# A change to a kernel

A Trainium2 kernel in Tile. Each change is traced through the code before it is run; then its result is given, and at the end why.

## The inputs

From the reference program:

~~~python
kernel_name = 'mk_adj_resnorm_d4_adj_128_9e183b'
~~~

The reference program's inputs, by name, type and shape:

~~~text
x: float32 [2708, 128]
adj: float32 [2708, 2708]
L0_gnn_W1: float32 [128, 128]
L0_gnn_b1: float32 [128]
L0_gnn_W2: float32 [128, 128]
L0_gnn_b2: float32 [128]
L1_gnn_W: float32 [128, 128]
L1_gnn_a: float32 [1, 256]
L2_gnn_W: float32 [128, 128]
L2_gnn_b: float32 [128]
L3_gnn_W: float32 [128, 256]
L3_gnn_b: float32 [128]
~~~

## The kernel

This version passes the check below. Parts that the changes do not touch are left out, as marked.

~~~python
from contextlib import ExitStack
import concourse.bass as bass
import concourse.tile as tile
from concourse import mybir
from concourse.masks import make_identity
from concourse._compat import with_exitstack
F32 = mybir.dt.float32
U32 = mybir.dt.uint32
I32 = mybir.dt.int32
BF16 = mybir.dt.bfloat16
AF = mybir.ActivationFunctionType
ALU = mybir.AluOpType
AX = mybir.AxisListType
P = 128
CW = 512
RES = 6
TOPK = 4
BJ = 62
KC = 126
# ... lines 20 to 25 left out
class Due:
    def __init__(self):
        self.n, self.work = 0, []
    def at(self, n, f, *args):
        self.work.append((n, len(self.work), f, args))
        self.work.sort(key=lambda w: w[:2])
# ... lines 32 to 56 left out
):
    nc = tc.nc
    N, D = x.shape
    assert D == P
    T = (N + P - 1) // P
# ... lines 62 to 64 left out
    C = len(starts)
    assert N - starts[-1] <= CW
    FULL = N // P
    LAST = N - FULL * P
    S = T - RES
    NB = (N + BJ - 1) // BJ
    NCH = NB // CH
    NQ = NB // 2
    assert NB == NCH * CH == NQ * 2 and NCH >= 8 and 2 * NCH <= 32 and NB * 2 <= P
    HALF = N // 2
    pw = [min(P, N - t * P) for t in range(T)]
# ... lines 76 to 82 left out
    chunk_tiles = [range(a // P, (a + w + P - 1) // P) for a, w in zip(starts, cw)]
    const = ctx.enter_context(tc.tile_pool(name="const", bufs=1))
    big = ctx.enter_context(tc.tile_pool(name="big", bufs=1))
    stream = ctx.enter_context(tc.tile_pool(name="stream", bufs=3))
    small = ctx.enter_context(tc.tile_pool(name="small", bufs=3))
    psum = ExitStack()
    acc_pool = psum.enter_context(tc.tile_pool(name="acc", bufs=6, space=bass.MemoryType.PSUM))
    mis_pool = psum.enter_context(tc.tile_pool(name="mis", bufs=2, space=bass.MemoryType.PSUM))
    dram = ctx.enter_context(tc.tile_pool(name="dram", bufs=1, space=bass.MemoryType.DRAM))
    def acc_tile():
        return acc_pool.tile([P, CW], F32, tag="acc", name="acc")
    def mis_tile():
        return mis_pool.tile([P, CW], F32, tag="mis", name="mis")
# ... lines 96 to 98 left out
    for _ in range(3):
        strip = stream.tile([P, N], F32, tag="strip", name="strip")
        nc.gpsimd.memset(strip, 0.0)
    xs = big.tile([P, T, D], F32, tag="xs", name="xs")
    if LAST:
        nc.gpsimd.memset(xs[:, FULL, :], 0.0)
    def load_x(ts):
        t0, t1 = ts[0], min(ts[-1] + 1, FULL)
        nc.sync.dma_start(xs[:, t0:t1, :], x[t0 * P : t1 * P, :].rearrange("(t p) d -> p t d", p=P))
        if t1 <= ts[-1]:
            nc.sync.dma_start(xs[:LAST, FULL, :], x[FULL * P :, :])
    ident = const.tile([P, P], F32, tag="ident", name="ident")
# ... lines 111 to 118 left out
        return load_const(bass.AP(tensor=src.tensor, offset=src.offset, ap=[[0, P], [1, cols]]), cols, name)
    hT = big.tile([P, N], F32, tag="hT", name="hT")
# ... lines 121 to 128 left out
        s = pool.tile([P, 4, CW], F32, tag="strip", name="part")
# ... lines 130 to 134 left out
    def spread(rows, engine=None):
        for g in range(1, GROUPS):
            (engine or nc.scalar.copy)(rows[few(g)], rows[few(0)])
    def by_panels(weights, done, tick=None, ready=(), first=None, behind=None):
        ready = list(ready)
        accs = {}
        def product(c, i, src, w):
            lhsT = weights(i)[few(c) if i == FULL else slice(None)]
            start = c not in accs
            if start:
                accs[c] = acc_tile()
            stop = tick is None and i == (FULL if c % GROUPS == 0 else FULL - 1)
            nc.tensor.matmul(accs[c][: lhsT.shape[-1], :w], lhsT=lhsT, rhs=src, start=start, stop=stop)
        for c in range(C):
            w = cw[c]
            for i in [*(first if first and c == 0 else range(FULL)), *([FULL] if c % GROUPS == 0 else [])]:
# ... lines 151 to 157 left out
                if i < S:
                    if i % 4 == 0:
                        if ready:
                            part = ready.pop(0)
                        elif behind is not None:
                            with tc.issue_after(behind):
                                part = load_panel(i // 4, c)
                            behind = None
                        else:
                            part = load_panel(i // 4, c)
# ... lines 168 to 196 left out
        t0, t1 = ts[0], ts[-1] + 1
# ... lines 198 to 200 left out
    def add_bias(b):
        nc.vector.tensor_add(xs, xs, b[:, None, :].to_broadcast([P, T, D]))
    def normalize(ts, xs):
        t0, t1 = ts[0], ts[-1] + 1
# ... lines 205 to 215 left out
    def linear(t, wgt):
        po = mis_tile()
        nc.tensor.matmul(po[: pw[t], :D], lhsT=hT[:, t * P : t * P + pw[t]], rhs=wgt, start=True, stop=True)
        return po
    deg = const.tile([P, T], F32, tag="deg", name="deg")
# ... lines 221 to 224 left out
    att1 = ctx.enter_context(tc.tile_pool(name="att1", bufs=1))
    rr = att1.tile([P, T], F32, tag="rr", name="rr")
    cc = att1.tile([P, T], F32, tag="cc", name="cc")
    e_r = att1.tile([P, T], F32, tag="e_r", name="e_r")
    f_r = att1.tile([P, T], F32, tag="f_r", name="f_r")
    f_out = att1.tile([P, T], F32, tag="f_out", name="f_out")
    csort = att1.tile([P, NQ], F32, tag="csort", name="csort")
    g_col = att1.tile([P, NQ], F32, tag="g_col", name="g_col")
    g_inv = att1.tile([P, NQ], F32, tag="g_inv", name="g_inv")
    cnt_max = att1.tile([P, 1], F32, tag="cnt_max", name="cnt_max")
    flag = att1.tile([P, 1], I32, tag="flag", name="flag")
    slot_e = att1.tile([P, NB], F32, tag="slot_e", name="slot_e")
    slot_f = att1.tile([P, NB], F32, tag="slot_f", name="slot_f")
    row_j = att1.tile([P, NQ], U32, tag="row_j", name="row_j")
    slot_i = [att1.tile([P, NB], U32, tag=f"slot_i{h}", name=f"slot_i{h}") for h in range(2)]
    def atile(shape, name, dt=F32):
        return att1.tile([P] + shape, dt, tag=name, name=name)
    iota_i = atile([P], "iota_i", I32)
    nc.gpsimd.iota(iota_i, pattern=[[1, P]], base=0, channel_multiplier=0)
    iota = atile([P], "iota")
    nc.vector.tensor_copy(iota, iota_i)
    node_i = atile([T], "node_i", I32)
    nc.gpsimd.iota(node_i, pattern=[[P, T]], base=0, channel_multiplier=1)
    node = atile([T], "node")
    nc.vector.tensor_copy(node, node_i)
    node_oob = atile([T], "node_oob")
    nc.vector.tensor_scalar_add(node_oob, node, -float(OOB))
    upper_b = atile([P], "upper_b", BF16)
    nc.gpsimd.memset(upper_b, 1.0)
    nc.gpsimd.affine_select(
        upper_b, upper_b, pattern=[[1, P]], compare_op=ALU.is_gt, fill=0.0, base=0, channel_multiplier=-1
    )
    not_before = atile([P], "not_before")
# ... lines 258 to 261 left out
    iota_b = atile([NB], "iota_b", BF16)
    nc.vector.tensor_copy(iota_b, iota[:, :NB])
    ones_b = atile([P], "ones_b", BF16)
    nc.vector.memset(ones_b, 1.0)
    ones_f = atile([P], "ones_f")
    nc.vector.memset(ones_f, 1.0)
    dead = atile([T], "dead")
    nc.vector.memset(dead, 0.0)
    if LAST:
        nc.vector.memset(dead[:, FULL : FULL + 1], 64.0)
        nc.vector.memset(dead[:LAST, FULL : FULL + 1], 0.0)
    after = atile([T], "after")
    for t in range(T):
# ... lines 275 to 280 stand in the diff
    sim = near_pool.tile([P, T, TOPK], F32, tag="sim", name="sim")
    y2_rows = dram.tile([N, D], F32, tag="y2_rows", name="y2_rows")
    xw_rows = dram.tile([N, D], F32, tag="xw_rows", name="xw_rows")
    with tc.tile_pool(name="knn", bufs=1) as knn:
        nsq = knn.tile([P, T], F32, tag="nsq", name="nsq")
        nsq3 = knn.tile([3, N], BF16, tag="nsq3", name="nsq3")
        ones3 = knn.tile([3, P], BF16, tag="ones3", name="ones3")
        nc.vector.memset(ones3, 1.0)
        zT = knn.tile([P, N], F32, tag="zT", name="zT")
# ... lines 290 to 295 stand in the diff
            for k, t in enumerate(ts):
                nc.tensor.matmul(
                    po[: pw[t], k * D : (k + 1) * D], lhsT=hT[:, t * P : t * P + pw[t]], rhs=w1_sb, start=True, stop=True
                )
            for k, t in enumerate(ts):
                p = pw[t]
                z = zs[t] = knn.tile([P, D], F32, tag="z", name="z", bufs=8)
                nc.vector.scalar_tensor_tensor(
                    z[:p], po[:p, k * D : (k + 1) * D], dinv[:p, t : t + 1], b1_sb[:p], op0=ALU.mult, op1=ALU.add
                )
                nc.vector.scalar_tensor_tensor(z[:p], z[:p], 0.1, z[:p], op0=ALU.mult, op1=ALU.max)
                junk = small.tile([P, D], F32, tag="junk", name="junk")
                nc.vector.scalar_tensor_tensor(
                    junk[:p], z[:p], -1.0, z[:p], op0=ALU.mult, op1=ALU.mult, accum_out=nsq[:p, t : t + 1]
                )
        def turn_z(c, ts):
            pt = mis_tile()
            for k, t in enumerate(ts):
                nc.tensor.transpose(pt[:, k * P : k * P + pw[t]], zs[t][: pw[t]], ident[: pw[t], : pw[t]])
            nc.scalar.copy(zT[:, cols[c]], pt[:, : cw[c]])
        def split_norms(c, ts):
            t0, w = ts[0], len(ts)
            parts = small.tile([P, 4, 3], F32, tag="parts", name="parts")
            rest = small.tile([P, 4], F32, tag="rest", name="rest")
            part_b = small.tile([P, 4], BF16, tag="part_b", name="part_b")
# ... lines 321 to 327 left out
        def turn_norms(c, ts, parts):
            ps = mis_tile()
            for t in ts:
                o = t * P - starts[c]
                nc.tensor.transpose(ps[:3, o : o + pw[t]], parts[: pw[t], t - ts[0], :], ident[: pw[t], : pw[t]])
            nc.scalar.copy(nsq3[:, cols[c]], ps[:3, : cw[c]])
        accs = [acc_tile() for _ in range(C)]
        def add(c, i, src, first=False, last=False):
# ... lines 336 to 338 left out
        due = Due()
        def add_group(c, g, part, last=False):
# ... lines 341 to 361 left out
        with (
            tc.tile_pool(name="load", bufs=4) as load,
            tc.tile_pool(name="degp", bufs=2) as degp,
            tc.manual_schedule(engines={nc.tensor.engine}),
        ):
            wait = None
            for c in range(C):
# ... lines 369 to 392 left out
                dps = mis_tile()
# ... lines 394 to 400 left out
                if t0 + full < t1:
                    nc.vector.tensor_copy(deg[:LAST, t0 + full : t1], dps[:LAST, full : full + 1])
                inv_sqrt(dinv[:, t0:t1], deg[:, t0:t1])
                scale_rows(y, xs, dinv, ts)
                if c == C - 1:
                    spread(y[:, FULL, :])
                wait = (c, c, parts[c] if c < G else None, c == C - 1)
                if c == C - 2:
# ... lines 409 to 415 left out
                    b2_sb = load_rows(b2, D, "b2")
# ... lines 417 to 421 left out
            assert (C, G) == (6, 4)
# ... lines 423 to 428 left out
            for c in (2, 1, 0):
                for g in range(c + 1, C):
                    if (c, g) == (1, 4):
                        rest(4, 5, True)
                        finish(4)
                    rest(c, g, g == C - 1)
                finish(c)
            due.flush()
        wae = atile([D + 2], "wae")
        nc.vector.tensor_copy(wae[:, :D], wa_sb)
        for n, half in enumerate((1, 0)):
            junk = small.tile([P, D], F32, tag="junk", name="junk")
            nc.vector.scalar_tensor_tensor(
                junk, wa_sb, 1.0, a_sb[:, half * D : (half + 1) * D],
                op0=ALU.mult, op1=ALU.mult, accum_out=wae[:, D + n : D + n + 1],
            )
# ... lines 445 to 450 stand in the diff
            nc.vector.tensor_add(nr, nr, nsq[:, t0:t1, None].to_broadcast([P, t1 - t0, TOPK]))
            nc.vector.tensor_scalar(nr, nr, 0.0, DIST_EPS, op0=ALU.min, op1=ALU.subtract)
            nc.scalar.activation(sm, nr, AF.Ln, scale=-1.0)
            nc.scalar.activation(sm, sm, AF.Exp, scale=0.5)
            nc.scalar.activation(sm, sm, AF.Exp, scale=-0.5)
            dd = d2inv[:, t0:t1]
            nc.vector.tensor_reduce(dd, sm, AX.X, ALU.add)
            nc.vector.tensor_add(dd, dd, deg[:, t0:t1])
            nc.scalar.activation(dd, dd, AF.Ln)
            nc.scalar.activation(dd, dd, AF.Exp, scale=-0.5)
            if t1 < T:
                nc.gpsimd.tensor_mul(
                    y2[:, t0:t1, :], xs[:, t0:t1, :], d2inv[:, t0:t1, None].to_broadcast([P, t1 - t0, D])
                )
# ... lines 465 to 470 stand in the diff
                y2_rows[t0 * P : full * P, :].rearrange("(t p) d -> p t d", p=P), y2[:, t0:full, :]
            )
            if full < t1:
                ins = queue.dma_start(y2_rows[FULL * P :, :], y2[:LAST, FULL, :])
            return ins.ins
        ready = [load_panel(g, 0) for g in range(3)]
        tc.keep_in_program_order(nc.scalar.preload_act_table_set("natural_log_exp_and_others"))
        with tc.tile_pool(name="keys", bufs=3) as keys:
            for n, t in enumerate([*range(4, S), *range(4), *range(S, T)]):
                p = pw[t]
                z2 = small.tile([P, P], F32, tag="z", name="z2")
                nc.scalar.mul(z2[:, :p], zT[:, t * P : t * P + p], 2.0)
                key = keys.tile([P, N], F32, tag="key", name="key")
                pks = [acc_tile() for _ in range(C)]
# ... lines 485 to 487 left out
                if n:
                    for c in range(C):
                        norms(c)
                for c in range(C) if n else (5, 3, 2, 4, 1, 0):
                    if not n:
                        norms(c)
                    cs = cols[c]
                    nc.tensor.matmul(pks[c][:p, : cw[c]], lhsT=z2[:, :p], rhs=zT[:, cs], start=False, stop=True)
                    nc.scalar.copy(key[:p, cs], pks[c][:p, : cw[c]])
                nc.vector.max(near[:p, t, :], key[:p])
                nc.vector.max_index(where[:p, t, :], near[:p, t, :], key[:p])
                if t == T - 6:
                    weigh(range(0, T - 5))
# ... lines 501 to 506 stand in the diff
    js_pool = psum.enter_context(tc.tile_pool(name="places", bufs=1, space=bass.MemoryType.PSUM))
    rk_pool = psum.enter_context(tc.tile_pool(name="rk", bufs=1, space=bass.MemoryType.PSUM))
    wide = ctx.enter_context(tc.tile_pool(name="wide", bufs=1))
    xwe = wide.tile([P, T, D + 1], F32, tag="wide", name="xwe")
    late = ExitStack()
    got_pool = late.enter_context(tc.tile_pool(name="got", bufs=16, side="right"))
# ... lines 513 to 534 stand in the diff
            p = pw[t]
            o = t * P - starts[c]
            nc.tensor.matmul(
                acc[:, o : o + p], lhsT=near_sum[:p, t, :], rhs=ident[:p, :p], start=False, stop=(t == ts[-1])
            )
    if LAST:
        nc.gpsimd.memset(xwe[:, FULL, :], 0.0)
        nc.gpsimd.memset(cc[:, FULL:], 0.0)
    c_row = hT
    rows_m = atile([T], "rows_m")
    rows_d = atile([T], "rows_d")
    nc.vector.memset(rows_d, 0.0)
    add_bias(b2_sb)
    rk = rk_pool.tile([P, T], F32, tag="rk", name="rk")
    def norm0(ts):
        po = mis_tile()
        for k, t in enumerate(ts):
            nc.tensor.matmul(
                po[: pw[t], k * D : (k + 1) * D], lhsT=hT[:, t * P : t * P + pw[t]], rhs=w2_sb, start=True, stop=True
            )
        for k, t in enumerate(ts):
            p = pw[t]
            nc.vector.scalar_tensor_tensor(
                xs[:p, t, :], po[:p, k * D : (k + 1) * D], d2inv[:p, t : t + 1], xs[:p, t, :],
                op0=ALU.mult, op1=ALU.add,
            )
        normalize(ts, xs)
    xTs, masks = {}, {}
    def turn(c):
        pt = mis_tile()
        for t in chunk_tiles[c]:
            o = t * P - starts[c]
            nc.tensor.transpose(pt[:, o : o + pw[t]], xs[: pw[t], t, :], ident[: pw[t], : pw[t]])
        xTs[c] = sum_pool.tile([P, CW], F32, tag="xT", name="xT", bufs=3)
        nc.scalar.copy(xTs[c][:, : cw[c]], pt[:, : cw[c]])
    def find_c(c):
        pc = mis_tile()
        nc.tensor.matmul(pc[:, : cw[c]], lhsT=w_c, rhs=xTs[c][:, : cw[c]], start=True, stop=True)
        nc.scalar.copy(c_row[:, cols[c]], pc[:, : cw[c]])
        for t in chunk_tiles[c]:
            p, o = pw[t], t * P - starts[c]
            own = small.tile([P, P], F32, tag="junk", name="own")
            nc.vector.scalar_tensor_tensor(
                own[:p, :p], pc[:p, o : o + p], 1.0, ident[:p, :p], op0=ALU.mult, op1=ALU.mult,
                accum_out=cc[:p, t : t + 1],
            )
    def times_w(c, t):
        p, o = pw[t], t * P - starts[c]
        po = mis_tile()
        nc.tensor.matmul(po[:p, : D + 1], lhsT=xTs[c][:, o : o + p], rhs=wae[:, : D + 1], start=True, stop=True)
        nc.scalar.copy(xwe[:p, t, : D + 1], po[:p, : D + 1])
    def compare(t):
        p, o = pw[t], t * P
        s = cc[:p, t : t + 1]
        mask = masks[t] = sum_pool.tile([P, N], BF16, tag="mask", name="mask", bufs=3)
        if t in by_dve:
            nc.vector.tensor_scalar(
                mask[:p, : o + p], c_row[:p, : o + p], s, 0.0, op0=ALU.is_ge, op1=ALU.add,
                accum_out=rows_m[:p, t : t + 1],
            )
        else:
            nc.vector.tensor_scalar(mask[:p, : o + p], c_row[:p, : o + p], s, None, op0=ALU.is_ge)
        eq = small.tile([P, P], F32, tag="junk", name="eq")
        nc.vector.scalar_tensor_tensor(
# ... lines 599 to 605 stand in the diff
            junk = sum_pool.tile([P, N], BF16, tag="copy", name="junk")
            nc.scalar.activation(junk[:p, :w], masks[t][:p, :w], AF.Copy, accum_out=rows_m[:p, t : t + 1])
    def rank_columns(t):
        p = pw[t]
        for u in range(t):
            nc.tensor.matmul(
                rk[:, u : u + 1], lhsT=masks[t][:p, u * P : (u + 1) * P], rhs=ones_b[:p, :1],
                start=(t == 1 and u == 0), stop=(t == T - 1), skip_group_check=True,
# ... lines 614 to 666 stand in the diff
        )
        due.flush()
    late.close()
    sums = ExitStack()
    more_pool = sums.enter_context(tc.tile_pool(name="more", bufs=2, side="right"))
    ready = [load_panel(g, 0, more_pool if (g + 1) % 5 > 2 else stream) for g in range(S // 4)]
    ready.append(load_panel(0, 1))
    lwx = ctx.enter_context(tc.tile_pool(name="lwx", bufs=1))
    val_q = lwx.tile([P, T, 3, NQ], F32, tag="xws", name="val_q")
    val_b = lwx.tile([P, T, 3, NB], F32, tag="lw", name="val_b")
    lc_pool = sums.enter_context(tc.tile_pool(name="lc", bufs=1))
    lc = lc_pool.tile([P, T, 32], F32, tag="lc", name="lc")
    with tc.tile_pool(name="rank", bufs=1) as rank:
        def rtile(shape, name, dt=F32):
            return rank.tile([P] + shape, dt, tag=name, name=name)
        order = ExitStack()
        order.enter_context(tc.manual_schedule(engines={nc.tensor.engine, nc.vector.engine, nc.scalar.engine}))
        nc.vector.tensor_copy(rr, xwe[:, :, D])
        nc.scalar.activation(e_r, rr, AF.Exp)
        nc.scalar.activation(f_r, rr, AF.Exp, scale=0.01)
        def on_all(row, col, n0=0, n1=NQ):
            for o in range(n0 * P, min(n1 * P, row.shape[-1]), CW):
                e = min(row.shape[-1], o + CW)
                ps = mis_tile()
                for k in range(o, e, P):
                    nc.tensor.transpose(ps[:, k - o : k - o + P], col[:, k // P : k // P + 1].to_broadcast([P, P]), ident)
                nc.scalar.activation(row[:, o:e], ps[:, : e - o], AF.Exp, scale=0.99)
        nc.gpsimd.dma_start(
            xw_rows[: FULL * P, :].rearrange("(t p) d -> p t d", p=P), xwe[:, :FULL, :D]
        )
        nc.gpsimd.dma_start(xw_rows[FULL * P :, :], xwe[:LAST, FULL, :D])
        nc.vector.memset(lc[:, :, 2 * NCH :], 0.0)
        neg_r = rtile([T], "neg_r")
        nc.vector.tensor_scalar_mul(neg_r, rr, -1.0)
        rk_f = rtile([T], "rk_f")
        nc.vector.memset(rk_f, float(OOB))
# ... lines 703 to 705 left out
        lp = pw[T - 1]
# ... lines 707 to 709 left out
            first = big.tile([P, n, T], F32, tag="hT", name=name)
# ... lines 711 to 775 left out
        hot_in = big.tile([P, N], F32, tag="hT", name="hot_in")
        in_q = val_q[:, :, 2, :]
        grid_q = [P, T, NQ]
        nc.vector.tensor_tensor(
            in_q, tile_j[:, :, None].to_broadcast(grid_q), iota[:, None, :NQ].to_broadcast(grid_q), op=ALU.is_equal
        )
        for n, v in enumerate((node_oob, cc)):
            nc.vector.tensor_mul(val_q[:, :, n, :], in_q, v[:, :, None].to_broadcast(grid_q))
        def ranked(js):
            nc.vector.tensor_scalar_add(row_j, js[:, :NQ], float(OOB))
            nc.vector.tensor_copy(csort, js[:, NQ : 2 * NQ])
            xws = lwx.tile([P, NQ, D], F32, tag="xws", name="xws")
            nc.gpsimd.memset(xws, 0.0)
            nc.scalar.activation(g_col, csort, AF.Exp, scale=0.99)
            nc.scalar.activation(g_inv, csort, AF.Exp, scale=-0.99)
            return xws
        blk = rtile([T], "blk")
        blk_b = rtile([T], "blk_b", BF16)
        in_b = rtile([T, NB], "in_b", BF16)
        half_t = (T + 1) // 2
        halves = [(0, half_t), (half_t, T)]
        def find_blocks():
            c_edge = to_all(c_part)
            for t0, t1 in halves:
                n = t1 - t0
                ge = rtile([half_t, NB - 1], "ge")
                nc.vector.tensor_tensor(
                    ge[:, :n, :], c_edge[:, None, 1:NB].to_broadcast([P, n, NB - 1]),
                    neg_r[:, t0:t1, None].to_broadcast([P, n, NB - 1]), op=ALU.is_ge,
                )
                nc.vector.tensor_reduce(blk[:, t0:t1], ge[:, :n, :], AX.X, ALU.add)
                nc.vector.tensor_add(blk_b[:, t0:t1], blk[:, t0:t1], dead[:, t0:t1])
            for t0, t1 in halves:
                n = t1 - t0
                nc.vector.tensor_tensor(
                    in_b[:, t0:t1, :], blk_b[:, t0:t1, None].to_broadcast([P, n, NB]),
                    iota_b[:, None, :].to_broadcast([P, n, NB]), op=ALU.is_equal,
                )
            nc.vector.scalar_tensor_tensor(f_out, deg, 0.0, f_r, op0=ALU.is_gt, op1=ALU.mult)
            nc.vector.tensor_scalar_mul(f_out, f_out, -1.0)
        neg_e = rtile([T], "neg_e")
        def find_values():
            nc.vector.tensor_scalar_mul(neg_e, e_r, -1.0)
            for n, v in enumerate((node_oob, neg_e, f_r)):
# ... lines 820 to 826 stand in the diff
                    ps = mis_tile()
                    nc.tensor.matmul(ps[:, : (t1 - t0) * NB], lhsT=lhs, rhs=rhs, start=True, stop=True)
                    nc.scalar.copy(dst[:, t0:t1, :].rearrange("p t b -> p (t b)"), ps[:, : (t1 - t0) * NB])
        pos = rtile([T], "pos")
        def find_places():
# ... lines 832 to 837 stand in the diff
            nc.vector.tensor_reduce(pos, place, AX.X, ALU.add)
        def listed(sl):
            lw = lwx.tile([P, NB, BJ + 2], F32, tag="lw", name="lw")
            in_turn = sl[:, : 3 * NB].rearrange("p (v chain m) -> p v m chain", v=3, m=CH)
            for h in range(2):
                nc.vector.tensor_scalar(
                    slot_i[h].rearrange("p (m chain) -> p m chain", m=CH), in_turn[:, 0], 2.0, 2.0 * OOB + h,
                    op0=ALU.mult, op1=ALU.add,
                )
            for n, (v, at) in enumerate(((slot_e, KC), (slot_f, KC + 1))):
                nc.vector.tensor_scalar_add(
                    v.rearrange("p (m chain) -> p m chain", m=CH), in_turn[:, n + 1], ident[:, at : at + 1]
# ... lines 850 to 852 left out
        def weights(lw, g_row, blocks):
            for s in blocks:
                for b in (s, s + 1):
                    w, g = lw[:, b, 2:], g_row[:, b * (BJ + 2) + 2 : (b + 1) * (BJ + 2)]
                    if b % 2:
                        nc.vector.tensor_scalar(
                            w, g, slot_e[:, b : b + 1], slot_f[:, b : b + 1], op0=ALU.mult, op1=ALU.add
                        )
                    else:
                        nc.scalar.activation(w, g, AF.Relu, scale=slot_e[:, b : b + 1], bias=slot_f[:, b : b + 1])
# ... lines 863 to 865 left out
        carry = big.tile([P, NQ * P], F32, tag="y", name="carry")
        fold = rtile([2 * NCH], "fold")
        sel = rtile([2 * NB], "sel")
        plain = lwx.tile([P, 2], F32, tag="plain", name="plain")
        def find_sel():
            nc.vector.tensor_add(plain, ident[:, 0:2], ident[:, BJ + 2 : BJ + 4])
            nc.vector.tensor_add(plain[:, 1:2], plain[:, 0:1], plain[:, 1:2])
            nc.vector.tensor_scalar(plain[:, 0:1], plain[:, 1:2], -1.0, 1.0, op0=ALU.mult, op1=ALU.add)
            nc.vector.tensor_add(fold, ident[:, : 2 * NCH], ident[:, 32 : 32 + 2 * NCH])
            for g in (64, 96):
                nc.vector.tensor_add(fold, fold, ident[:, g : g + 2 * NCH])
# ... lines 877 to 889 left out
        def end_sums(c):
# ... lines 891 to 893 left out
            ps = mis_tile()
# ... lines 895 to 899 left out
        def between(c, i0):
# ... lines 901 to 914 left out
            if (c, i0) == (1, 8):
                work["hot"] = [ones_at(pos, n) for n in range(3)]
                work["xws"] = ranked(work["js"])
                work["sl"] = js_pool.tile([P, CW], F32, tag="places", name="sl")
            if (c, i0) == (1, 20):
                into_places(work["sl"], work["hot"][0], val_b, 0)
                work["hot"].append(ones_at(pos, 3))
                work["g_row"] = wide.tile([P, NQ * P], F32, tag="wide", name="g_row")
                on_all(work["g_row"], csort, 0, 4)
            if c == 2 and i0 < 16:
                if i0 < 12:
                    into_places(work["sl"], work["hot"][i0 // 4 + 1], val_b, i0 // 4 + 1)
                n0 = (4, 12, 20, NQ)[i0 // 4]
                on_all(work["g_row"], csort, n0, n0 + 8)
            if (c, i0) == (2, 8):
                work["lw"] = listed(work["sl"])
            if (c, i0) == (3, 4):
                work["gb"] = big.tile([P, N], F32, tag="hT", name="gb")
                on_all(work["gb"], rr, 0, 12)
            if (c, i0) == (3, 8):
                on_all(work["gb"], rr, 12, T)
            if (c, i0) in ((2, 20), (3, 20), (4, 20)):
                weights(work["lw"], work["g_row"], range((c - 2) * 16, min((c - 1) * 16, NB), 2))
        for c in range(C):
            w = cw[c]
            for i0 in range(0, FULL, 4):
                if i0 < S:
                    n = c * G + i0 // 4
                    part = ready[n] if n < len(ready) else load_next(n)
                for i in range(i0, min(i0 + 4, FULL)):
                    src = part[:, i % 4, :w] if i < S else res[:, i - S, cols[c]]
                    part_sum(c, i, i % 4, src, last=i + 4 >= FULL and (i % 4 or c % GROUPS) > 0)
                if i0 == 0 and c:
                    end_sums(c - 1)
                if i0 + 4 >= FULL and c % GROUPS == 0:
                    for n in range(c, c + GROUPS):
                        part_sum(n, FULL, 0, res[few(n), FULL - S, cols[n]], few(n), last=n == c)
                between(c, i0)
        xws, lw, gb = work["xws"], work["lw"], work["gb"]
        end_sums(C - 1)
        order.close()
    def gather_xw(q):
        nc.gpsimd.indirect_dma_start(
# ... lines 958 to 966 stand in the diff
        err = pool.tile([P, w], F32, tag=f"err{w}", name="err")
        nc.vector.tensor_mul(err, inv, num[:, :w])
        return err
    def mix_2(inv, err):
        nc.vector.scalar_tensor_tensor(inv, err, 2.0, inv, op0=ALU.subtract, op1=ALU.mult)
    def mix_3(w, q, inv, col):
        nc.vector.scalar_tensor_tensor(
            inv, gb[:, col : col + w], g_inv[:, q : q + 1], inv, op0=ALU.max, op1=ALU.mult
        )
    def add_up(w, q, inv, haccs):
        for o in range(0, w, CW):
            e = min(w, o + CW)
            nc.tensor.matmul(
                haccs[:, o:e], lhsT=xws[:, q, :], rhs=inv[:, o:e], start=(q == 0), stop=(q == NQ - 1)
            )
    sums.close()
    psum.close()
    adj_half = adjT.rearrange("n (h k) -> (n h) k", h=2)
    WIDE = 2 * CW
    NARROW = HALF - WIDE
    assert 0 < NARROW <= CW
    def block(s):
        return s % NCH * CH + s // NCH
    steps = [(h, q) for h in range(2) for q in range(NQ)]
    rows = {}
    def load(i):
        h, q = steps[i]
        rows[i] = stream.tile([P, 2, HALF], F32, tag="strip", name="rows")
        for n in range(2):
            nc.gpsimd.indirect_dma_start(
                out=rows[i][:KC, n, :], out_offset=None, in_=adj_half[:, :],
                in_offset=bass.IndirectOffsetOnAxis(ap=slot_i[h][:KC, 2 * q + n : 2 * q + n + 1], axis=0),
                bounds_check=2 * N - 1, oob_is_err=False,
            )
            b = block(2 * q + n)
            nc.sync.dma_start(
                rows[i][KC : KC + 2, n, :], carry[2 * b : 2 * b + 2, h * HALF : (h + 1) * HALF]
            )
        if h == 0:
            gather_xw(q)
    m_rows = wide.tile([P, T, D], F32, tag="wide", name="m_rows")
    mT = m_rows.rearrange("p t d -> p (t d)")[:, :N]
    mixed = carry.rearrange("p (t d) -> p t d", d=D)
# ... lines 1010 to 1024 stand in the diff
                    num = dps.tile([P, 3 * CW], F32, tag="num", name="num")
                    for i in range(T):
                        wts = dense.tile([P, P], F32, tag="wts", name="wts", bufs=2)
                        nc.vector.tensor_scalar(
# ... lines 1029 to 1046 stand in the diff
                nc.scalar.copy(mT[:, h * HALF : (h + 1) * HALF], hacc[:, :HALF])
    def block_layer():
        with (
            tc.tile_pool(name="own", bufs=2) as own,
            tc.tile_pool(name="ops", bufs=1, space=bass.MemoryType.PSUM) as ops,
        ):
            nc.scalar.preload_act_table_set("natural_log_exp_and_others")
            nums, invs, haccs = {}, {}, {}
            pieces = {"wide": (0, WIDE, 2), "narrow": (WIDE, NARROW, 1)}
            def find_num(i, piece):
                q, (c0, w, bufs) = steps[i][1], pieces[piece]
                num = nums[i, piece] = ops.tile([P, w], F32, tag=f"num{w}", name="num", bufs=bufs)
                for o in range(0, w, CW):
                    e = min(w, o + CW)
                    for n in range(2):
                        nc.tensor.matmul(
                            num[n * (BJ + 2) : (n + 1) * (BJ + 2), o:e], lhsT=lw[:, 2 * q + n, :],
                            rhs=rows[i][:, n, c0 + o : c0 + e], start=True, stop=True,
                        )
            def find_inv(i, piece):
                invs[i, piece] = invert(pieces[piece][1], nums[i, piece], own, 3)
            def keep(i, piece, err):
                (h, q), (c0, w, _) = steps[i], pieces[piece]
                for n in range(2):
                    b = block(2 * q + n) + 1
                    if b % CH:
                        o = h * HALF + c0
                        nc.sync.dma_start(
                            carry[2 * b : 2 * b + 2, o : o + w], err[n * (BJ + 2) : n * (BJ + 2) + 2, :]
                        )
            def add(i):
                h, q = steps[i]
                if q == 0:
                    haccs[h] = ops.tile([P, 3 * CW], F32, tag="hacc", name="hacc")
                for piece, (c0, w, _) in pieces.items():
                    add_up(w, q, invs[i, piece], haccs[h][:, c0 : c0 + w])
            engines = {nc.tensor, nc.vector, nc.scalar, nc.sync, nc.gpsimd}
            with tc.manual_schedule(engines={e.engine for e in engines}):
# ... lines 1085 to 1127 left out
    def two_layers(arm, first):
        nonlocal acc_pool, mis_pool, hT
        acc_pool = arm.enter_context(tc.tile_pool(name="acc2", bufs=3, space=bass.MemoryType.PSUM))
        mis_pool = arm.enter_context(tc.tile_pool(name="mis2", bufs=5, space=bass.MemoryType.PSUM))
        hT = gb
# ... lines 1133 to 1154 left out
        def end_layer2(c, ts):
            for t in ts:
                p = pw[t]
                po = linear(t, wl_sb)
# ... lines 1159 to 1165 left out
        for t in range(T):
# ... lines 1167 to 1169 left out
            xT = small.tile([P, P], F32, tag="z", name="xT")
            nc.scalar.copy(xT[:, :p], pt[:, :p])
            po = mis_tile()
# ... lines 1173 to 1175 left out
        def end_layer3(c, ts):
            for t in ts:
                p = pw[t]
                po = linear(t, wh_sb)
# ... lines 1180 to 1198 left out
def kernel(**inputs):
# ... lines 1200 to 1218 left out
    for name, a in ins:
        a = np.ascontiguousarray(a)
        arrays[f"in_{name}"] = a
        args.append(nc.dram_tensor(f"in_{name}", a.shape, mybir.dt.from_np(a.dtype), kind="ExternalInput").ap())
    shape = arrays["in_x"].shape
    args.append(nc.dram_tensor("out_0", shape, F32, kind="ExternalOutput").ap())
# ... lines 1225 to 1228 left out
~~~

## The check

Each version is built for the chip and then run in the instruction-level simulator with its race detector on. The run must end, and the outputs must be finite and agree with the reference within bounds. A version can fail by a data race, a semaphore race, a deadlock, NaN or inf, wrong values, a read of memory that it has not written, or a refusal by the build. The simulator fills memory that was never written with NaN and refuses most reads of bytes that still belong to an earlier tile. Tile gives a tile its slot at its first write; tiles of one tag take their slots in the order in which the code first writes them, while other ready work may be reordered; a deadlock over slots is found when the kernel is built.

## Change 1, to the kernel above

~~~diff
--- before.py
+++ after.py
@@ -275,6 +275,9 @@
         nc.gpsimd.memset(after[:, t : t + 1], float(N - t * P - pw[t]))
     edge = atile([NB], "edge")
     nc.vector.tensor_scalar_mul(edge, iota[:, :NB], float(BJ))
+    own_sim = atile([T], "own_sim")
+    lone = atile([T], "lone")
+    nc.vector.memset(lone, 0.0)
     near_pool = ctx.enter_context(tc.tile_pool(name="near", bufs=1))
     near = near_pool.tile([P, T, 8], F32, tag="near", name="near")
     where = near_pool.tile([P, T, 8], U32, tag="where", name="where")
@@ -290,6 +293,7 @@
         nc.vector.memset(nsq, 0.0)
         if LAST:
             nc.vector.memset(near[:, FULL, :], 0.0)
+            nc.vector.memset(where[:, FULL, :], 0)
         zs = {}
         def make_z(ts):
             po = mis_tile()
@@ -445,6 +449,32 @@
         w_c = atile([P], "w_c")
         nc.vector.tensor_copy(w_c, wae[:, D + 1 :].to_broadcast([P, P]))
         y2 = big.tile([P, T, D], F32, tag="y", name="y2")
+        def others(ts, engine):
+            t0, t1 = ts[0], ts[-1] + 1
+            n = t1 - t0
+            wf, eq, sm = near[:, t0:t1, :TOPK], near[:, t0:t1, TOPK:], sim[:, t0:t1, :]
+            own = own_sim[:, t0:t1]
+            four = slot_e[:, : 4 * n].rearrange("p (t k) -> p t k", k=4)
+            three = slot_e[:, : 3 * n].rearrange("p (t k) -> p t k", k=3)
+            nc.scalar.copy(wf, where[:, t0:t1, :TOPK])
+            nc.vector.tensor_tensor(
+                eq, wf, node[:, t0:t1, None].to_broadcast([P, n, TOPK]), op=ALU.is_equal
+            )
+            engine.tensor_mul(four, eq, sm)
+            engine.tensor_add(own, four[:, :, 0], four[:, :, 1])
+            for k in (2, 3):
+                engine.tensor_add(own, own, four[:, :, k])
+            for k in (1, 2, 3):
+                engine.tensor_add(eq[:, :, k], eq[:, :, k - 1], eq[:, :, k])
+            for v in (wf, sm):
+                engine.tensor_sub(three, v[:, :, 1:], v[:, :, :3])
+                engine.tensor_mul(three, three, eq[:, :, :3])
+                engine.tensor_add(v[:, :, :3], v[:, :, :3], three)
+            engine.tensor_copy(where[:, t0:t1, TOPK : TOPK + 3], wf[:, :, :3])
+            for t in ts:
+                engine.tensor_scalar(
+                    lone[: pw[t], t : t + 1], eq[: pw[t], t - t0, 3:], -1.0, 1.0, op0=ALU.mult, op1=ALU.add
+                )
         def weigh(ts):
             t0, t1 = ts[0], ts[-1] + 1
             nr, sm = near[:, t0:t1, :TOPK], sim[:, t0:t1, :]
@@ -465,6 +495,9 @@
             else:
                 scale_rows(y2, xs, d2inv, ts)
                 spread(y2[:, FULL, :])
+            if t1 < T:
+                for a in range(t0, t1, 11):
+                    others(range(a, min(a + 11, t1)), nc.gpsimd)
             full = min(t1, FULL)
             queue = nc.gpsimd if t1 < T else nc.sync
             ins = queue.dma_start(
@@ -501,6 +534,7 @@
                 if t == T - 3:
                     weigh(range(T - 5, T - 2))
             written = weigh(range(T - 2, T))
+            others(range(T - 2, T), nc.vector)
     psum.close()
     acc_pool = psum.enter_context(tc.tile_pool(name="acc1", bufs=3, space=bass.MemoryType.PSUM))
     mis_pool = psum.enter_context(tc.tile_pool(name="mis1", bufs=3, space=bass.MemoryType.PSUM))
@@ -513,22 +547,21 @@
     near_sum_pool = late.enter_context(tc.tile_pool(name="near_sum", bufs=1, side="right"))
     sum_pool = late.enter_context(tc.tile_pool(name="sum", bufs=1, side="right"))
     near_sum = near_sum_pool.tile([P, T, D], F32, tag="near_sum", name="near_sum")
+    def gather_near(got, t, k):
+        p = pw[t]
+        nc.gpsimd.indirect_dma_start(
+            out=got[:p, :], out_offset=None, in_=y2_rows[:, :],
+            in_offset=bass.IndirectOffsetOnAxis(ap=where[:p, t, k : k + 1], axis=0),
+            bounds_check=N - 1, oob_is_err=False,
+        )
     def sum_near(t):
         p = pw[t]
         g = near_sum[:p, t, :]
-        for k in range(TOPK):
+        nc.vector.tensor_scalar_mul(g, y2[:p, t, :], own_sim[:p, t : t + 1])
+        for k in range(TOPK - 1):
             got = got_pool.tile([P, D], F32, tag="got", name="got")
-            nc.gpsimd.indirect_dma_start(
-                out=got[:p, :], out_offset=None, in_=y2_rows[:, :],
-                in_offset=bass.IndirectOffsetOnAxis(ap=where[:p, t, k : k + 1], axis=0),
-                bounds_check=N - 1, oob_is_err=False,
-            )
-            if k == 0:
-                nc.vector.tensor_scalar_mul(g, got[:p], sim[:p, t, k : k + 1])
-            else:
-                nc.vector.scalar_tensor_tensor(
-                    g, got[:p], sim[:p, t, k : k + 1], g, op0=ALU.mult, op1=ALU.add
-                )
+            gather_near(got, t, TOPK + k)
+            nc.vector.scalar_tensor_tensor(g, got[:p], sim[:p, t, k : k + 1], g, op0=ALU.mult, op1=ALU.add)
     def add_near(c, acc):
         ts = chunk_tiles[c]
         for t in ts:
@@ -599,7 +632,7 @@
             eq[:p, :p], c_row[:p, o : o + p], s, not_before[:p, :p], op0=ALU.is_equal, op1=ALU.mult,
             accum_out=rows_d[:p, t : t + 1],
         )
-    by_dve = (chunk_tiles[C - 2][-1], T - 1)
+    by_dve = (T - 1,)
     def rank_rows(t):
         p, w = pw[t], t * P + pw[t]
         if t not in by_dve:
@@ -614,53 +647,37 @@
             )
     due = Due()
     at = due.at
-    near_at = [28, 32, 37, 41] + [42 + (24 * (t - 4)) // 5 for t in range(4, 15)] + [97, 102, 109, 116, 123, 128, 131]
+    near_at = [24 + (23 * t) // 5 for t in range(T)]
     for t in range(T):
         at(near_at[t], sum_near, t)
+    ended = [-16]
     def end_pass2(c, acc):
-        n = max(due.n + 1, near_at[chunk_tiles[c][-1]] + 3)
+        n = max(due.n + 1, near_at[chunk_tiles[c][-1]] + 3, ended[-1] + 16)
+        ended.append(n)
         ts = chunk_tiles[c]
         def finish():
             add_near(c, acc)
             nc.scalar.copy(hT[:, cols[c]], acc[:, : cw[c]])
         at(n, finish)
-        if c < C - 2:
+        if c < C - 1:
             at(n + 2, norm0, ts)
             at(n + 9, turn, c)
             at(n + 11, find_c, c)
             for k, t in enumerate(ts):
                 at(n + 13 + 2 * k, compare, t)
-                if c < C - 3:
-                    at(n + 14 + 2 * k, times_w, c, t)
+                at(n + 14 + 2 * k, times_w, c, t)
                 at(n + 16 + 2 * k, rank_rows, t)
                 if t:
-                    at(n + 19 + 2 * k, rank_columns, t)
-        elif c == C - 2:
+                    at(n + 17 + 2 * k, rank_columns, t)
+        else:
             at(n + 2, norm0, ts)
-            at(n + 9, turn, c)
-            at(n + 11, find_c, c)
-            at(n + 13, compare, ts[0])
-        else:
-            a, b, d = chunk_tiles[C - 2]
-            at(n + 1, rank_rows, a)
-            at(n + 2, compare, b)
-            at(n + 3, rank_rows, b)
-            at(n + 4, norm0, ts)
-            for t in chunk_tiles[C - 3]:
-                at(n + 5, times_w, C - 3, t)
-            at(n + 6, compare, d)
-            at(n + 7, rank_columns, a)
-            at(n + 7, rank_columns, b)
-            at(n + 8, turn, c)
-            at(n + 9, find_c, c)
-            at(n + 10, rank_columns, d)
-            for t in chunk_tiles[C - 2]:
-                at(n + 10, times_w, C - 2, t)
+            at(n + 3, turn, c)
+            at(n + 4, find_c, c)
             for k, t in enumerate(ts):
-                at(n + 11 + k, compare, t)
-                at(n + 11 + k, times_w, c, t)
-                at(n + 11 + k, rank_rows, t)
-                at(n + 14 + k, rank_columns, t)
+                at(n + 5 + k, compare, t)
+                at(n + 5 + k, times_w, c, t)
+                at(n + 5 + k, rank_rows, t)
+                at(n + 6 + k, rank_columns, t)
     with tc.manual_schedule(engines={nc.tensor.engine, nc.vector.engine, nc.scalar.engine}):
         by_panels(
             rows_of(y2), end_pass2, due.tick, ready, [*range(S - 4), *range(S, T - 2), *range(S - 4, S), T - 2], written
@@ -820,7 +837,13 @@
                 nc.vector.tensor_mul(val_b[:, :, n, :], in_b, v[:, :, None].to_broadcast([P, T, NB]))
         counts = wide.tile([P, 2, T, NB], F32, tag="wide", name="counts")
         totals, place = counts[:, 0], counts[:, 1]
+        lone_part = rtile([1], "lone_part")
+        lone_all = rtile([1], "lone_all")
         def count():
+            nc.vector.tensor_reduce(lone_part, lone, AX.X, ALU.add)
+            ps = mis_tile()
+            nc.tensor.matmul(ps[:, :1], lhsT=ones_f, rhs=lone_part, start=True, stop=True)
+            nc.scalar.copy(lone_all, ps[:, :1])
             for t0, t1 in halves:
                 rhs = in_b[:, t0:t1, :].rearrange("p t b -> p (t b)")
                 for dst, lhs in ((totals, ones_b), (place, upper_b)):
@@ -832,6 +855,7 @@
             for t in range(1, T):
                 nc.vector.tensor_add(totals[:, t, :], totals[:, t - 1, :], totals[:, t, :])
             nc.vector.reduce_max(cnt_max, totals[:, T - 1, :], AX.X)
+            nc.vector.scalar_tensor_tensor(cnt_max, lone_all, float(P), cnt_max, op0=ALU.mult, op1=ALU.add)
             nc.vector.tensor_copy(flag, cnt_max)
             nc.vector.tensor_add(place[:, 1:, :], place[:, 1:, :], totals[:, : T - 1, :])
             nc.vector.tensor_mul(place, place, in_b)
@@ -958,9 +982,12 @@
             out=xws[:, q, :], out_offset=None, in_=xw_rows[:, :],
             in_offset=bass.IndirectOffsetOnAxis(ap=row_j[:, q : q + 1], axis=0), bounds_check=N - 1, oob_is_err=False,
         )
-    def invert(w, num, pool, bufs):
+    def invert(w, num, pool, bufs, sums=True):
         inv = pool.tile([P, w], F32, tag=f"inv{w}", name="inv", bufs=bufs)
-        nc.scalar.activation(inv, num[:, :w], AF.Ln, scale=plain[:, 0:1], bias=plain[:, 1:2])
+        if sums:
+            nc.scalar.activation(inv, num[:, :w], AF.Ln, scale=plain[:, 0:1], bias=plain[:, 1:2])
+        else:
+            nc.scalar.activation(inv, num[:, :w], AF.Ln)
         nc.scalar.activation(inv, inv, AF.Exp, scale=-1.0)
         return inv
     def mix_1(w, num, inv, pool):
@@ -1010,15 +1037,71 @@
     EARLY = HALF // P
     over = nc.values_load(flag[0:1, 0:1], min_val=0, max_val=N)
     def dense_layer():
+        nonlocal mis_pool, hT
         with (
             tc.tile_pool(name="dense", bufs=1) as dense,
             tc.tile_pool(name="dps", bufs=1, space=bass.MemoryType.PSUM) as dps,
+            tc.tile_pool(name="dmis", bufs=2, space=bass.MemoryType.PSUM) as mis_pool,
         ):
             nc.scalar.preload_act_table_set("natural_log_exp_and_others")
-            for q in range(NQ):
-                ps = dps.tile([P, 3 * CW], F32, tag="num", name="ps")
-                nc.tensor.transpose(ps[:, :P], csort[:, q : q + 1].to_broadcast([P, P]), ident)
-                nc.scalar.activation(carry[:, q * P : (q + 1) * P], ps[:, :P], AF.Exp, scale=0.99)
+            hT = gb
+            y2g = carry.rearrange("p (t d) -> p t d", d=D)
+            nc.sync.dma_start(y2g[:, :FULL, :], y2_rows[: FULL * P, :].rearrange("(t p) d -> p t d", p=P))
+            nc.sync.dma_start(y2g[:LAST, FULL, :], y2_rows[FULL * P :, :])
+            load_x(range(T))
+            add_bias(b2_sb)
+            def strip_of(i, h):
+                s = stream.tile([P, HALF], F32, tag="strip", name="part")
+                nc.sync.dma_start(s[: pw[i]], adjT[i * P : i * P + pw[i], h * HALF : (h + 1) * HALF])
+                return s
+            def product(out, weights, i, s):
+                for c0 in range(0, HALF, CW):
+                    c1 = min(HALF, c0 + CW)
+                    nc.tensor.matmul(
+                        out[:, c0:c1], lhsT=weights, rhs=s[: pw[i], c0:c1], start=(i == 0), stop=(i == T - 1)
+                    )
+            for h in range(2):
+                hacc = dps.tile([P, 3 * CW], F32, tag="hacc", name="hacc")
+                for i in range(T):
+                    product(hacc, y2g[: pw[i], i, :], i, strip_of(i, h))
+                nc.scalar.copy(hT[:, h * HALF : (h + 1) * HALF], hacc[:, :HALF])
+            nc.vector.memset(xws[:, FULL, :], 0.0)
+            nc.vector.memset(rr, 0.0)
+            nc.vector.memset(csort, 0.0)
+            for t in range(T):
+                p, o = pw[t], t * P
+                g = dense.tile([P, D], F32, tag="g", name="g")
+                nc.vector.tensor_scalar_mul(g[:p], y2g[:p, t, :], own_sim[:p, t : t + 1])
+                fourth = small.tile([P, 1], F32, tag="fourth", name="fourth")
+                nc.vector.tensor_mul(fourth[:p], lone[:p, t : t + 1], sim[:p, t, TOPK - 1 :])
+                for k, w in [*((TOPK + k, sim[:p, t, k : k + 1]) for k in range(TOPK - 1)), (TOPK - 1, fourth[:p])]:
+                    got = dense.tile([P, D], F32, tag="got", name="got")
+                    gather_near(got, t, k)
+                    nc.vector.scalar_tensor_tensor(g[:p], got[:p], w, g[:p], op0=ALU.mult, op1=ALU.add)
+                ps = mis_tile()
+                nc.tensor.transpose(ps[:, :p], g[:p], ident[:p, :p])
+                nc.vector.tensor_add(hT[:, o : o + p], hT[:, o : o + p], ps[:, :p])
+            for c in range(C):
+                norm0(chunk_tiles[c])
+            for t in range(T):
+                p = pw[t]
+                ps = mis_tile()
+                nc.tensor.transpose(ps[:, :p], xs[:p, t, :], ident[:p, :p])
+                xT = dense.tile([P, P], F32, tag="xT", name="xT")
+                nc.scalar.copy(xT[:, :p], ps[:, :p])
+                po = mis_tile()
+                nc.tensor.matmul(po[:p, : D + 2], lhsT=xT[:, :p], rhs=wae, start=True, stop=True)
+                nc.scalar.copy(xws[:p, t, :], po[:p, :D])
+                nc.vector.tensor_copy(rr[:p, t : t + 1], po[:p, D : D + 1])
+                nc.vector.tensor_copy(csort[:p, t : t + 1], po[:p, D + 1 : D + 2])
+            nc.scalar.activation(e_r, rr, AF.Exp)
+            nc.scalar.activation(f_r, rr, AF.Exp, scale=0.01)
+            nc.scalar.activation(g_col, csort, AF.Exp, scale=0.99)
+            nc.scalar.activation(g_inv, csort, AF.Exp, scale=-0.99)
+            nc.vector.scalar_tensor_tensor(f_out, deg, 0.0, f_r, op0=ALU.is_gt, op1=ALU.mult)
+            nc.vector.tensor_scalar_mul(f_out, f_out, -1.0)
+            on_all(gb, rr)
+            on_all(carry, csort)
             for h in range(2):
                 hacc = dps.tile([P, 3 * CW], F32, tag="hacc", name="hacc")
                 for q in range(NQ):
@@ -1029,18 +1112,10 @@
                             wts[: pw[i]], carry[: pw[i], q * P : (q + 1) * P],
                             e_r[: pw[i], i : i + 1], f_r[: pw[i], i : i + 1], op0=ALU.mult, op1=ALU.max,
                         )
-                        s = stream.tile([P, HALF], F32, tag="strip", name="part")
-                        nc.sync.dma_start(s[: pw[i]], adjT[i * P : i * P + pw[i], h * HALF : (h + 1) * HALF])
-                        for c0 in range(0, HALF, CW):
-                            c1 = min(HALF, c0 + CW)
-                            nc.tensor.matmul(
-                                num[:, c0:c1], lhsT=wts[: pw[i]], rhs=s[: pw[i], c0:c1],
-                                start=(i == 0), stop=(i == T - 1),
-                            )
+                        product(num, wts[: pw[i]], i, strip_of(i, h))
                     if h == 0:
-                        gather_xw(q)
                         nc.scalar.mul(xws[:, q, :], xws[:, q, :], g_col[:, q : q + 1])
-                    inv = invert(HALF, num, dense, 1)
+                    inv = invert(HALF, num, dense, 1, sums=False)
                     mix_2(inv, mix_1(HALF, num, inv, dense))
                     mix_3(HALF, q, inv, h * HALF)
                     add_up(HALF, q, inv, hacc)
~~~

### Trace

1. The diff, hunk by hunk.
- 275: new `att1` tiles `own_sim`, `lone` [P, T]; `lone` zeroed.
- 290: memset of `where[:, FULL, :]` (U32).
- 445: `others` reuses `near`, `slot_e` as scratch, writes `sim`, `own_sim`, `lone`, `where[..., 4:7]`.
- 465, 501: `others` called on GpSimd inside `weigh`, on VectorE for the last two tiles.
- 513: `gather_near`; `sum_near` reads `y2` and `own_sim`, three gathers instead of four.
- 599, 614: `by_dve`, `near_at`, `ended`, new step times; tags `xT`, `mask`, `mis`, bank `rk`.
- 820, 832: `lone_part`, `lone_all`, one more `mis` matmul, `cnt_max` raised by 128 per lone row.
- 958: `invert` gains `sums`.
- 1010, 1029: `dense_layer` recomputes pass 2; new PSUM pool `dmis` (2 banks); touches `gb`, `carry`, `xs`, `xws`, `rr`, `csort`.

2. Sizes. The old `near_at` has 4 + 11 + 7 = 22 entries, so T = 22. The old `a, b, d = chunk_tiles[C - 2]` gives three tiles for chunk 4, C = 6. `LAST` is used by unguarded DMAs, so FULL = 21 and N lies between 2689 and 2815. With `NB == NCH * CH == NQ * 2` and BJ = 62, NB is even, 44 or 46; `NCH >= 8` and `2 * NCH <= 32` exclude 46 = 2 × 23, so NB = 44, NQ = 22, N ≤ 2728. Chunks: 0–3, 4–7, 8–11, 12–15, 16–18, 19–21 follows if the first four are full; `starts` is left out.

3. Does the scratch fit `slot_e` [P, 44]? `weigh(range(0, 17))` calls `others` for 0–10 (n = 11, 4n = 44) and 11–16 (24). `weigh(range(17, 20))` gives n = 3, the last call n = 2. The largest exactly fills the tile. `listed` rewrites all 44 columns later, before `weights` reads them.

4. First reads in `others`. `where[:, t, :4]` comes from `max_index` on `[:p]`; for tile 21 the new memset covers the other partitions. `near[:, FULL]` is zeroed, so `sim[:, 21]` is finite on all partitions: nr = −DIST_EPS, Ln of a positive number. The key loop order is 4–15, 0–3, 16–21, so at t = 16 tiles 0–16 are done, at t = 19 tiles 17–19. `wf` overwrites `near[..., :4]` after `AF.Ln` has read it, a dependency on the tile that Tile orders.

5. Arithmetic, one row with the node itself at k = 1: eq = (0,1,0,0), own = sim1, cumulative eq = (0,1,1,1). `three` = (v1−v0, v2−v1, v3−v2) times (0,1,1), so v becomes (v0, v2, v3). Indices are below 2^24 and stay exact; `sim` takes one rounding. lone = 1 − 1 = 0. A row without itself: eq all 0, own = 0, lone = 1. In `lone`, `eq[: pw[t], t - t0, 3:]` is [p, 1], and dead rows of tile 21 keep the memset 0. The reduce into `d2inv` reads `sm` before the shift.

6. Operand legality. The GpSimd calls touch SBUF only, and every operand starts at partition 0. All GpSimd arithmetic is fp32 add, sub, mul, as with the existing `nc.gpsimd.tensor_mul`; `is_equal` stays on VectorE. The conversions are U32→F32 on ScalarE and F32→U32 in a GpSimd `tensor_copy`; the Trainium skill does not say whether the builder accepts these two. Consecutive GpSimd instructions use identical partition ranges, so each core reads what it wrote itself. The gathers read `where[..., 4:7]` as offsets through a tracked tile.

7. `sum_near` reads `y2[:p, t, :]`, tag `y`. The next printed tile of that tag is `carry`, created after pass 2 has been flushed, and `rows_of(y2)` already holds `y2` through that pass. `near_at[t]` = 24, 28, 33, 37 … 120; chunk ends plus 3: 40, 59, 77, 96, 109, 123. Each `finish` comes at least 3 steps after its last `sum_near`.

8. Schedule with spacing of at least 16, at the tightest. Chunk c has `compare` at n+13, 15, 17, 19 and `rank_columns` at n+17, 19, 21, 23. Mask slots (3): the fourth `compare` at n+19 needs the first mask, whose readers stand at n+16 and n+17. The next chunk's first `compare` is at n+29 or later; for the last chunk it is at n5+5 ≥ n4+21, while chunk 4 (three tiles) ends its `rank_columns` at n4+21, queued earlier and so sorted first. Masks 19, 20, 21: `rank_columns(19)` at n5+6 precedes `compare(21)` at n5+7 and `rank_columns` order stays ascending, so `start=(t == 1 and u == 0)` remains the first write of `rk`. `compare(t)` reads `c_row[: o + p]`, whose chunks are written by `find_c` of its own chunk and of each earlier one, at n+11 (n+4 for the last chunk); `finish` of the next chunk writes other columns of `hT`. `xT` has 3 slots and its last reader is at n+20, long before the fourth `turn`. `rows_m` is written for tiles 0–20 by `rank_rows`, for 21 by `compare`. The body of `Due.tick` is left out.

9. `count`. `lone_part` sums all 128 partitions of written data; the fp32 matmul with `ones_f` is [128,128] × [128,1] with `start=True`. A row's own key is 2z·z − |z|² = |z|², the maximum over columns, so it misses the top four only with four or more near-duplicate rows. Then the flag is ≥ 128 and selects the dense arm, by lines left out. `max_val=N` is exceeded only with more than 21 lone rows.

10. Dense arm, PSUM. `psum.close()` has freed all banks; `hacc` 3 + `num` 3 + `dmis` 2 = 8 of 8. `mis_tile` and `norm0` read `mis_pool` and `hT` from the enclosing scope, which `nonlocal` rebinds; `two_layers` rebinds both again. HALF − WIDE ≤ 512, so `product` writes three pieces, one bank each, with `start` at i = 0.

11. Dense arm, SBUF and names. New tiles `g`, `got`, `xT` are 512 B each. `rr` and `csort` are `att1` tiles; `xws`, `gb`, `carry` are live. `csort` has NQ = 22 = T columns and `y2g` has 22 blocks, so index 21 is in range. `on_all(carry, csort)` covers 2816 columns; `on_all(gb, rr)` ends on o = 2560, where the transposes write 256 columns of a 512 tile. `xws[:, FULL]`, `rr`, `csort` are zeroed before the partial writes. `y2g` is read only on `[: pw[i]]`. `where[..., 3]` is never overwritten, and `sim[..., 3]` keeps the fourth weight. `on_all` overwrites `gb` after `norm0` has read it as `hT`.

12. Removed blocks carry no explicit waits; Tile derives all semaphores. `written` is still the DMA instruction returned by `weigh`.

13. Weighing. No printed line leads to a failure. The riskiest new access is `slot_e[:, : 4 * n]` as scratch, closed by the step 11 in `range(t0, t1, 11)` against NB = 44; next is the read of `where[:, 21]`, closed by its new memset. The remaining risk is a build refusal of a dtype-converting copy, or something in the dense arm that depends on omitted lines. The forecast is a pass.

Verdict before the run: it passes the check (chance of passing: 66 in 100).

### Result

The version passed the check. It also gave the right result on a Trainium2 chip.

## Why change 1 passed

A near version read memory that it had not written, or went out of bounds:

~~~text
RuntimeError: Attempt to read data for sbuf tensor where_178 (id: 51) accessed memory that's partially uninitialized
~~~

From that version to this one:

~~~diff
--- before.py
+++ after.py
@@ -294,4 +294,5 @@
         if LAST:
             nc.vector.memset(near[:, FULL, :], 0.0)
+            nc.vector.memset(where[:, FULL, :], 0)
         zs = {}
         def make_z(ts):
~~~

The easiest place to break is the new read in `others`, `nc.scalar.copy(wf, where[:, t0:t1, :TOPK])`, which covers all 128 partitions. The only earlier writer of those columns is `nc.vector.max_index(where[:p, t, :], ...)` with `p = pw[t]`. For tile `FULL` that is `LAST` partitions, fewer than 128. The call `others(range(T - 2, T), nc.vector)` includes that tile, so partitions `LAST` to 127 of `where[:, FULL, :TOPK]` have no writer except the new `nc.vector.memset(where[:, FULL, :], 0)`. The memset stands before the key loop, so `max_index` then overwrites the live rows.

The near version lacks only that line, and its message calls `where_178` partially uninitialized. The message names the tensor but not the instruction; the reader is likely this copy. The deciding rule is the check's: a copy's read of never-written bytes fails, even in rows whose results are unused.

The kernel before the change needed no such memset, because its only printed read was `where[:p, t, k : k + 1]`, inside the written rows. The other full-partition inputs of `others` are covered: `sim[:, FULL]` is computed from the zeroed `near[:, FULL, :]` and `nsq`. The near version on a chip: not run.

The trace in hindsight. Step 4 decided it: "the new memset covers the other partitions"; step 13 ranked it second.

Step 5, "`sim` takes one rounding": the shift is a subtraction and an addition, so up to two.

Step 9, "only with more than 21 lone rows": N rows in 44 blocks give `cnt_max` ≥ 62, and 21 × 128 + 62 = 2750 > 2728 ≥ N, so 21 suffice.

Step 8, "queued earlier and so sorted first", does not follow from the printed lines: the second sort key is `len(self.work)` at insertion, which is queue order only if the left-out `Due.tick` never shortens the list. The tie is harmless for the slots, because mask 19 takes the slot of mask 16, whose last reader is at n4+17.

The result settles step 6: both converting copies build. Steps 2, 7 and 8 rested on left-out `starts` and `Due.tick`, step 9 on left-out `norms` and the branch. No run shows that `dense_layer` executed, so the values of steps 10 and 11 count as not run.

To carry over. When a change adds a whole-tile read such as `x[:, t0:t1]` of a tile whose writers use `[:p]`, check that the partitions beyond `LAST` in the short last tile have a writer before that read.
